# A change to a kernel

A Trainium2 kernel in Tile for eight cores. Each change is traced through the code before it is run; then its result is given, and at the end why.

## The inputs

From the reference program:

~~~python
kernel_name = 'mk_macaron_d1_jaxref_r8_1ba0fc'
_drawn_inputs = setup_float32
def setup_float32(seed: int=0):
    np.random.seed(seed)
    _w = jnp.asarray
    def _L0_attn_setup():
        import jax, jax.numpy as jnp
        import numpy as np
        DIM = 128
        HEADS = 16
        DIM_HEAD = 64
        INNER = HEADS * DIM_HEAD
        EPS = 1e-10
        def safe_softmax(s):
            m = jnp.max(s, axis=-1, keepdims=True)
            e = jnp.exp(s - m)
            return e / (jnp.sum(e, axis=-1, keepdims=True) + EPS)
        key = jax.random.key(0)
        ks = jax.random.split(key, 6)
        B, N = (4, 256)
        x = jax.random.normal(ks[0], (B, N, DIM), dtype=jnp.float32)
        s_in = 1.0 / np.sqrt(DIM)
        s_inner = 1.0 / np.sqrt(INNER)
        Wq = jax.random.uniform(ks[1], (INNER, DIM), jnp.float32, -s_in, s_in)
        Wk = jax.random.uniform(ks[2], (INNER, DIM), jnp.float32, -s_in, s_in)
        Wv = jax.random.uniform(ks[3], (INNER, DIM), jnp.float32, -s_in, s_in)
        Wo = jax.random.uniform(ks[4], (DIM, INNER), jnp.float32, -s_inner, s_inner)
        bo = jax.random.uniform(ks[5], (DIM,), jnp.float32, -s_inner, s_inner)
        return {'x': x, 'Wq': Wq, 'Wk': Wk, 'Wv': Wv, 'Wo': Wo, 'bo': bo}
    _L0_attn_in = _L0_attn_setup()
    def _L0_ffn_setup():
        import jax, jax.numpy as jnp
        import numpy as np
        TOP_K = 8
        key = jax.random.key(0)
        k0, k1, k2, k3, k4 = jax.random.split(key, 5)
        B, S, D, E, F = (4, 256, 128, 64, 96)
        scale = 0.02
        return {'hidden_states': jax.random.normal(k0, (B, S, D), dtype=jnp.float32), 'gate_w': jax.random.normal(k1, (E, D), dtype=jnp.float32) * scale, 'gate_proj': jax.random.normal(k2, (E, D, F), dtype=jnp.float32) * scale, 'up_proj': jax.random.normal(k3, (E, D, F), dtype=jnp.float32) * scale, 'down_proj': jax.random.normal(k4, (E, F, D), dtype=jnp.float32) * scale}
    _L0_ffn_in = _L0_ffn_setup()
    _d = {'L0_attn_x': _L0_attn_in['x'], 'L0_attn_Wq': _L0_attn_in['Wq'], 'L0_attn_Wk': _L0_attn_in['Wk'], 'L0_attn_Wv': _L0_attn_in['Wv'], 'L0_attn_Wo': _L0_attn_in['Wo'], 'L0_attn_bo': _L0_attn_in['bo'], 'L0_ffn_gate_w': _L0_ffn_in['gate_w'], 'L0_ffn_gate_proj': _L0_ffn_in['gate_proj'], 'L0_ffn_up_proj': _L0_ffn_in['up_proj'], 'L0_ffn_down_proj': _L0_ffn_in['down_proj']}
    _x0 = _d['L0_attn_x']
    _d['L0_attn_x'] = jax.random.normal(jax.random.fold_in(jax.random.key(0), 1), (16, 256, 128), dtype=_x0.dtype)
    del _x0
    return _d
def setup_float32(seed=0):
    import zlib
    import numpy as np
    out = dict(_drawn_inputs(seed))
    spreads = {}
    factors = {'L0_attn_Wq': 4.633,
     'L0_attn_Wk': 4.598,
     'L0_attn_bo': 2.804,
     'L0_ffn_gate_w': 8.0,
     'L0_ffn_gate_proj': 8.0,
     'L0_ffn_up_proj': 8.0,
     'L0_ffn_down_proj': 8.0}
    for name, (base, spread) in spreads.items():
        noise = np.random.default_rng([zlib.crc32(name.encode()), seed]).standard_normal(out[name].shape)
        drawn = base * np.exp(spread * noise) if base else spread * noise
        out[name] = jnp.asarray(drawn.astype(out[name].dtype))
    for name, factor in factors.items():
        out[name] = (out[name] * factor).astype(out[name].dtype)
    return out
def setup_inputs():
    return {k: jnp.asarray(v).astype(jnp.bfloat16) for k, v in setup_float32(0).items()}
~~~

## The kernel

This version passes the check below.

~~~python
from itertools import islice, zip_longest
from concourse import mybir
import concourse.bass as bass
from concourse.masks import make_identity
ACT = mybir.ActivationFunctionType
ALU = mybir.AluOpType
AX = mybir.AxisListType
ET = mybir.EngineType
BF = mybir.dt.bfloat16
F32 = mybir.dt.float32
PSUM = bass.MemoryType.PSUM
NCORES = 8
E, F, D = 64, 96, 128
NJ, NC3 = 16, 3
LN_EPS = 1e-5
SM_EPS = 1e-10
def input_shard_spec():
    return {"L0_attn_x": (("core_a", "core_b", "hbm"), None, None)}
def kernel(tc, ins, outs):
    nc = tc.nc
    out = outs[0][:, :, :]
    ins = {k: v[tuple(slice(None) for _ in v.shape)] for k, v in ins.items()}
    x_in = ins["L0_attn_x"]
    wg_in = ins["L0_ffn_gate_proj"]
    wu_in = ins["L0_ffn_up_proj"]
    wd_in = ins["L0_ffn_down_proj"]
    with (
        tc.sbuf_pool(name="const", bufs=1) as cp,
        tc.sbuf_pool(name="work", bufs=2) as wp,
        tc.tile_pool(name="psA", bufs=6, space=PSUM) as psA,
        tc.tile_pool(name="psY", bufs=2, space=PSUM) as psY,
        tc.manual_schedule(engines={ET.SP, ET.Activation}),
    ):
        def spdma(out, in_):
            return nc.sync.dma_start(out=out, in_=in_)
        xb = cp.tile([128, 2, 2, D], BF, name="xb")
        for b in range(2):
            spdma(xb[:, b], x_in[b].rearrange("(p c) d -> p c d", c=2))
        gwn = cp.tile([E, D], BF, name="gwn")
        spdma(gwn[:], ins["L0_ffn_gate_w"][:, :])
        wg = cp.tile([128, E * F], BF, name="wg")
        wu = cp.tile([128, E * F], BF, name="wu")
        wd = cp.tile([128, NJ, NC3 * D], BF, name="wd")
        wd_v = wd_in.rearrange("e f d -> (e f d)").rearrange("(j p q) -> p j q", p=128, q=NC3 * D)
        def load_gu(e0, e1):
            for w, src in ((wg, wg_in), (wu, wu_in)):
                spdma(w[:, e0 * F:e1 * F].rearrange("p (e f) -> p e f", f=F),
                      src[e0:e1].rearrange("e d f -> d e f"))
        def load_d(j0, j1):
            spdma(wd[:, j0:j1], wd_v[:, j0:j1])
        load_gu(0, 4)
        load_gu(4, 12)
        load_gu(12, 24)
        load_gu(24, 32)
        load_d(0, 3)
        load_gu(32, 40)
        warm = cp.tile([128, 1], F32, name="warm")
        nc.vector.memset(warm[:], 0.0)
        nc.scalar.activation(warm[:], warm[:], ACT.Silu)
        id32 = cp.tile([128, 128], F32, name="id32")
        make_identity(nc, id32[:])
        idb = cp.tile([128, 128], BF, name="idb")
        nc.scalar.copy(idb[:], id32[:])
        onec = cp.tile([128, 1], BF, name="onec")
        nc.vector.memset(onec[:], 1.0)
        mhalf = cp.tile([128, 1], F32, name="mhalf")
        nc.vector.memset(mhalf[:], -0.5)
        ones1 = cp.tile([1, 128], BF, name="ones1")
        nc.vector.memset(ones1[:], 1.0)
        vt = [cp.tile([128, 2, 16, 65], BF, name=f"v{b}") for b in range(2)]
        for b in range(2):
            nc.gpsimd.memset(vt[b][:, :, :, 64:65], 1.0)
        gwT = cp.tile([128, E], F32, name="gwT")
        zz = cp.tile([128, 512], BF, name="zz")
        nc.vector.memset(zz[:], 0.0)
        for _ in range(11):
            pz = psA.tile([128, 512], F32, name="pz", tag="a")
            nc.tensor.matmul(pz[:], lhsT=zz[:, 0:128], rhs=zz[:], start=True, stop=True)
        pace = [1]
        def W(k):
            for _ in range(k * pace[0]):
                yield
        NS = 4
        sel = cp.tile([E, 4 * NS, 32], BF, name="sel")
        nc.gpsimd.tensor_copy(sel[:], idb[:E, 0:4 * NS].unsqueeze(2).to_broadcast([E, 4 * NS, 32]))
        def flat(ap):
            return ap.rearrange("p a t -> p (a t)")
        def layernorm(x, xh, C, lw=2):
            st = wp.tile([128, C, 6], F32, name=f"st{C}")
            mv = wp.tile([128, C, 2], F32, name=f"mv{C}")
            for c in range(C):
                nc.vector.bn_stats(st[:, c], x[:, c])
            for c in range(C):
                nc.vector.bn_aggr(mv[:, c], st[:, c])
            rs = wp.tile([128, C], F32, name=f"rs{C}")
            nc.vector.tensor_scalar(rs[:], mv[:, :, 1], LN_EPS, None, ALU.add)
            for k in range(0, C, 2):
                nc.gpsimd.tensor_tensor(out=rs[:, k:k + 2], in0=rs[:, k:k + 2], in1=mhalf[:].to_broadcast([128, 2]),
                                        op=ALU.pow)
            yield from W(lw)
            for c in range(C):
                nc.vector.tensor_scalar(xh[:, c], x[:, c], mv[:, c, 0:1], rs[:, c:c + 1], ALU.subtract, ALU.mult)
        def route_x(x, xT, C, box, lw=2, lx=1):
            xh = wp.tile([128, C, D], F32, name=f"xh{C}")
            yield from layernorm(x, xh, C, lw)
            yield from W(lx)
            xT32 = wp.tile([128, C, 128], F32, name=f"xT32{C}")
            for k in range(0, C, 2):
                pt = psA.tile([128, 2, 128], F32, name="pt", tag="a")
                for c in range(2):
                    nc.tensor.transpose(pt[:, c], xh[:, k + c], id32[:])
                nc.scalar.copy(xT[:, 128 * k:128 * k + 256], flat(pt[:]))
                nc.vector.tensor_copy(xT32[:, k:k + 2], pt[:])
            box.append(xT32)
        def route_w(xT32, C, tagn, post, exp=False, lag=2):
            pl = psA.tile([128, C, E], F32, name="pl", tag="a")
            for c in range(C):
                nc.tensor.matmul(pl[:, c], lhsT=xT32[:, c], rhs=gwT[:], start=True, stop=True)
            lg = wp.tile([128, C, E], F32, name=f"lg{C}")
            nc.vector.tensor_copy(lg[:], pl[:])
            m8 = wp.tile([128, C, 8], F32, name=f"m8{C}")
            lr = wp.tile([128, C, E], F32, name=f"lr{C}")
            nm = wp.tile([128, C], F32, name=f"nm{C}")
            th = wp.tile([128, C, E], F32, name=f"th{C}")
            ee = wp.tile([128, C, E], F32, name=f"ee{C}")
            for c in range(C):
                nc.vector.max(m8[:, c], lg[:, c])
            nc.vector.tensor_scalar(nm[:], m8[:, :, 0], -1.0 if exp else -0.5, None, ALU.mult)
            yield from W(1)
            for c in range(C):
                nc.scalar.activation(th[:, c], lg[:, c], ACT.Exp if exp else ACT.Tanh, bias=nm[:, c:c + 1],
                                     scale=1.0 if exp else 0.5)
                nc.vector.match_replace(lr[:, c], m8[:, c], lg[:, c], -3.0e38)
            nc.vector.tensor_tensor(out=lr[:], in0=lr[:], in1=lg[:], op=ALU.not_equal)
            yield from W(1)
            if exp:
                nc.vector.tensor_tensor(out=ee[:], in0=th[:], in1=lr[:], op=ALU.mult)
            else:
                nc.vector.tensor_scalar(lg[:], th[:], -1.0, 1.0, ALU.mult, ALU.add)
                nc.vector.scalar_tensor_tensor(ee[:], th[:], 1.0, lr[:], ALU.add, ALU.mult)
                for k in range(0, C, 2):
                    nc.vector.reciprocal(lg[:, k:k + 2], lg[:, k:k + 2])
                yield from W(1)
                nc.vector.tensor_tensor(out=ee[:], in0=ee[:], in1=lg[:], op=ALU.mult)
            sm = wp.tile([128, C], F32, name=f"sm{C}")
            nc.vector.tensor_reduce(out=sm[:], in_=ee[:], axis=AX.X, op=ALU.add)
            nc.vector.reciprocal(sm[:], sm[:])
            cw = wp.tile([128, C, E], BF, name=f"cw{C}")
            for c in range(C):
                nc.vector.tensor_scalar(cw[:, c], ee[:, c], sm[:, c:c + 1], 0.5, ALU.mult, ALU.mult)
            yield from W(lag)
            pc = psA.tile([E, C, 128], BF, name="pc", tag="a")
            for c in range(C):
                nc.tensor.transpose(pc[:, c], cw[:, c], idb[:])
            cwT = wp.tile([E, C * 128], BF, name=f"cwT{C}")
            nc.vector.tensor_copy(cwT[:], flat(pc[:]))
            dr = nc.dram_tensor(f"cw_{tagn}", [E, C * 128], BF)
            spdma(dr[:, :], cwT[:])
            post(dr, cwT)
        def spread(dr, wb, j0=0):
            for i in range(4):
                spdma(wb[32 * i:32 * i + 32, j0:], dr[4 * j0 + i::4, :].unsqueeze(0).to_broadcast([32, NJ - j0, 256]))
        def spread_pe(cwT, wb):
            for j in range(0, NS, 2):
                p = psA.tile([128, 2, 256], F32, name="pw2", tag="a")
                for k in range(2):
                    nc.tensor.matmul(p[:, k], lhsT=flat(sel[:, 4 * (j + k):4 * (j + k) + 4]), rhs=cwT[:],
                                     start=True, stop=True)
                nc.vector.tensor_copy(wb[:, j:j + 2], p[:])
        wgv = wg[:].rearrange("p (j i c) -> p j c i", c=NC3, i=128)
        wuv = wu[:].rearrange("p (j i c) -> p j c i", c=NC3, i=128)
        class Ffn:
            def __init__(self, units, xT, wb, y, done, pool_of, sfx="", su_bufs=11, h_bufs=10, early=False):
                self.units, self.xT, self.wb, self.y, self.done = units, xT, wb, y, done
                self.pool_of, self.sfx, self.su_bufs, self.h_bufs, self.early = pool_of, sfx, su_bufs, h_bufs, early
                self.su, self.h = {}, {}
            def gu(self, n, m):
                j, b = self.units[n]
                if m == 0 and n not in self.su:
                    self.su[n] = wp.tile([128, 6, 256], BF, name="su" + self.sfx, bufs=self.su_bufs)
                g = psA.tile([128, 512], F32, name="g", tag="a")
                u = psA.tile([128, 512], F32, name="u", tag="a")
                for w, p in ((wgv, g), (wuv, u)):
                    if b is None:
                        nc.tensor.matmul(p[:], lhsT=w[:, j, m], rhs=self.xT[:], start=True, stop=True)
                    else:
                        for k in range(2):
                            q = 2 * m + k
                            nc.tensor.matmul(p[:, 256 * k:256 * k + 256], lhsT=w[:, 2 * j + q // 3, q % 3],
                                             rhs=self.xT[:, 256 * b:256 * b + 256], start=True, stop=True)
                s = wp.tile([128, 512], BF, name="s", bufs=4)
                nc.scalar.activation(s[:], g[:], ACT.Silu)
                so = flat(self.su[n][:, 2 * m:2 * m + 2])
                if (m == 2 and not (self.early and n < 8 and n % 2)) or (self.early and 3 * n + m < 7):
                    ub = wp.tile([128, 512], BF, name="ub", bufs=3)
                    nc.scalar.copy(ub[:], u[:])
                    (nc.gpsimd if self.early and n < 5 else nc.vector).tensor_mul(so, s[:], ub[:])
                else:
                    nc.vector.tensor_mul(so, s[:], u[:])
            def jb(self, v, i):
                j, b = self.units[v]
                return (j, i) if b is None else (2 * j + i, b)
            def hm(self, v, i):
                jj, bb = self.jb(v, i)
                assert bb + (0 if self.early else 2) in ready
                sv = self.su[v][:, i::2] if self.units[v][1] is None else self.su[v][:, 3 * i:3 * i + 3]
                if (v, i) not in self.h:
                    self.h[v, i] = wp.tile([128, 3, 256], BF, name="h" + self.sfx, bufs=self.h_bufs)
                (nc.gpsimd if self.pool_of(v, i) else nc.vector).tensor_mul(
                    self.h[v, i][:], sv, self.wb[:, bb, jj].unsqueeze(1).to_broadcast([128, 3, 256]))
            def down(self, v, i, c3, t):
                jj, bb = self.jb(v, i)
                if bb not in self.y:
                    self.y[bb] = psY.tile([128, 2, D], F32, name="y", tag="y")
                nc.tensor.matmul(
                    self.y[bb][:, t], lhsT=self.h[v, i][:, c3, 128 * t:128 * t + 128],
                    rhs=wd[:, jj, c3 * D:c3 * D + D],
                    start=(jj == 0 and c3 == 0 and t == 0),
                    stop=(jj == NJ - 1 and c3 == NC3 - 1), skip_group_check=True)
                if jj == NJ - 1 and c3 == NC3 - 1 and t == 1:
                    self.done(bb)
                if c3 == NC3 - 1 and t == 1:
                    del self.h[v, i]
            def run(self, hsched, dlag=0.0, dmin={}):
                N = len(self.units)
                dsched, pool_t = {}, 0.0
                for n in sorted(hsched):
                    for v in hsched[n]:
                        pool_t = max(pool_t, n + 0.3 + (dlag if n < 11 else 0.0))
                        pool_t += 0.7 * (self.pool_of(v, 0) + self.pool_of(v, 1))
                        dsched.setdefault(max(int(pool_t) + 1, dmin.get(v, 0)), []).append(v)
                for n in range(max(max(dsched), N - 1) + 1):
                    downs = [(v, i, c3, t) for v in dsched.get(n, []) for i in range(2)
                             for c3 in range(NC3) for t in range(2)]
                    for m in range(3):
                        if n < N:
                            self.gu(n, m)
                        if m == 0:
                            for v in hsched.get(n, []):
                                self.hm(v, 0)
                                self.hm(v, 1)
                                self.su[v] = None
                        for d in downs[(len(downs) * m) // 3:(len(downs) * (m + 1)) // 3]:
                            self.down(*d)
                        yield
        wnat, wT = {}, {}
        def load_attn_weights():
            for n in ("q", "k", "v"):
                wnat[n] = cp.tile([128, 8, D], BF, name=f"wn{n}")
                spdma(wnat[n][:], ins[f"L0_attn_W{n}"].rearrange("(a p) d -> p a d", p=128))
            wnat["o"] = cp.tile([128, 8, D], BF, name="wno")
            spdma(wnat["o"][:], ins["L0_attn_Wo"].rearrange("p (a d) -> p a d", d=D))
            bo2 = cp.tile([1, 2, D], BF, name="bo2")
            for c in range(2):
                spdma(bo2[:, c], ins["L0_attn_bo"].unsqueeze(0))
            return bo2
        def prep_attn_weights():
            for n in ("q", "k", "v", "o"):
                wT[n] = cp.tile([128, 8, D], BF, name=f"wT{n}")
                for hf in range(2):
                    p = psA.tile([128, 4, D], BF, name="pw", tag="a")
                    for a in range(4):
                        nc.tensor.transpose(p[:, a], wnat[n][:, 4 * hf + a], idb[:])
                    if n == "q":
                        nc.scalar.mul(wT[n][:, 4 * hf:4 * hf + 4], p[:], 0.125)
                    else:
                        nc.scalar.copy(wT[n][:, 4 * hf:4 * hf + 4], p[:])
                    yield
        rl = cp.tile([128, 2, 8, 2, 2], F32, name="rl")
        class Attn:
            def __init__(self, b):
                self.b = b
                self.qk, self.pe, self.o, self.oT = {}, {}, {}, {}
            def pre(self, x):
                b = self.b
                xh = wp.tile([128, 2, D], BF, name="xhb")
                yield from layernorm(x, xh, 2)
                yield from W(1)
                pt = psA.tile([128, 2, 128], BF, name="pta", tag="a")
                for c in range(2):
                    nc.tensor.transpose(pt[:, c], xh[:, c], idb[:])
                self.xT = wp.tile([128, 256], BF, name="xTa")
                nc.vector.tensor_copy(self.xT[:], flat(pt[:]))
                yield from W(1)
                for hp in range(2):
                    self.proj(hp)
                    yield
                for c in range(2):
                    for hf in range(2):
                        self.vproj(c, hf)
                        yield
                self.bias()
                for hp in range(2, 8):
                    self.proj(hp)
                    yield
            def vproj(self, c, hf):
                pv = psA.tile([128, 8, 64], F32, name="pv", tag="a")
                nc.tensor.matmul(flat(pv[:]), lhsT=self.xT[:, 128 * c:128 * c + 128],
                                 rhs=flat(wT["v"][:, 4 * hf:4 * hf + 4]), start=True, stop=True)
                nc.scalar.copy(vt[self.b][:, c, 8 * hf:8 * hf + 8, 0:64], pv[:])
            def bias(self):
                self.po = psY.tile([128, 2, D], F32, name="po", tag="y")
                nc.tensor.matmul(flat(self.po[:]), lhsT=ones1[:], rhs=flat(bo2[:]),
                                 start=True, stop=False, skip_group_check=True)
            def proj(self, hp):
                pqk = psA.tile([128, 2, 256], F32, name="pqk", tag="a")
                nc.tensor.matmul(pqk[:, 0], lhsT=wT["q"][:, hp], rhs=self.xT[:], start=True, stop=True)
                nc.tensor.matmul(pqk[:, 1], lhsT=wT["k"][:, hp], rhs=self.xT[:], start=True, stop=True)
                qk = wp.tile([128, 2, 256], BF, name="qk", bufs=16)
                nc.vector.tensor_copy(qk[:], pqk[:])
                self.qk[hp] = qk
            def scores(self, hp):
                qk = self.qk.pop(hp)
                ss = [psA.tile([128, 2, 256], F32, name=f"s{h}", tag="a") for h in "ab"]
                for kc in range(2):
                    for hh, s in enumerate(ss):
                        r = slice(64 * hh, 64 * hh + 64)
                        nc.tensor.matmul(s[:, kc], lhsT=qk[r, 1, 128 * kc:128 * kc + 128], rhs=qk[r, 0],
                                         start=True, stop=True)
                pe = wp.tile([128, 2, 2, 256], BF, name="pe", bufs=4)
                for hh, s in enumerate(ss):
                    nc.scalar.activation(pe[:, hh], s[:], ACT.Exp)
                self.pe[hp] = pe
            def scores_safe(self, hp):
                qk = self.qk.pop(hp)
                pe = wp.tile([128, 2, 2, 256], BF, name="pe", bufs=4)
                for hh in range(2):
                    r = slice(64 * hh, 64 * hh + 64)
                    s = psA.tile([128, 2, 256], F32, name="sq", tag="a")
                    for qc in range(2):
                        nc.tensor.matmul(s[:, qc], lhsT=qk[r, 0, 128 * qc:128 * qc + 128], rhs=qk[r, 1],
                                         start=True, stop=True)
                    nmx = wp.tile([128, 2], F32, name="nmx")
                    nc.vector.tensor_reduce(out=nmx[:], in_=s[:], axis=AX.X, op=ALU.max)
                    nc.vector.tensor_scalar(nmx[:], nmx[:], -1.0, None, ALU.mult)
                    p = wp.tile([128, 2, 256], BF, name="pq")
                    for qc in range(2):
                        nc.scalar.activation(p[:, qc], s[:, qc], ACT.Exp, bias=nmx[:, qc:qc + 1])
                    pT = psA.tile([128, 2, 256], BF, name="pT", tag="a")
                    for kc in range(2):
                        for qc in range(2):
                            nc.tensor.transpose(pT[:, kc, 128 * qc:128 * qc + 128], p[:, qc, 128 * kc:128 * kc + 128],
                                                idb[:])
                    nc.vector.tensor_copy(pe[:, hh], pT[:])
                self.pe[hp] = pe
            def av(self, hp):
                pe = self.pe.pop(hp)
                pav = psA.tile([128, 2, 2, 65], F32, name="pav", tag="a")
                for hh in range(2):
                    for qc in range(2):
                        for kc in range(2):
                            nc.tensor.matmul(pav[:, qc, hh], lhsT=pe[:, hh, kc, 128 * qc:128 * qc + 128],
                                             rhs=vt[self.b][:, kc, 2 * hp + hh], start=(kc == 0), stop=(kc == 1))
                r = rl[:, self.b, hp].unsqueeze(3)
                nc.vector.tensor_scalar(r, pav[:, :, :, 64:65], SM_EPS, None, ALU.add)
                nc.vector.reciprocal(r, r)
                o = wp.tile([128, 2, 2, 64], BF, name="o", bufs=4)
                nc.vector.tensor_mul(o[:], pav[:, :, :, 0:64], r.to_broadcast([128, 2, 2, 64]))
                self.o[hp] = o
            def outt(self, hp):
                o = self.o.pop(hp)
                pot = psA.tile([128, 2, 128], BF, name="pot", tag="a")
                for qc in range(2):
                    nc.tensor.transpose(pot[:, qc], o[:, qc].rearrange("p h d -> p (h d)"), idb[:])
                oT = wp.tile([128, 2, 128], BF, name="oT", bufs=4)
                nc.scalar.copy(oT[:], pot[:])
                self.oT[hp] = oT
            def outp(self, hp):
                oT = self.oT.pop(hp)
                for qc in range(2):
                    nc.tensor.matmul(self.po[:, qc], lhsT=oT[:, qc], rhs=wT["o"][:, hp],
                                     start=False, stop=(hp == 7), skip_group_check=True)
        x1 = cp.tile([128, 2, 2, D], F32, name="x1")
        x2 = cp.tile([128, 2, 2, D], F32, name="x2")
        x3 = [cp.tile([128, 2, D], BF, name=f"x3{b}") for b in range(2)]
        every = [cp.tile([128, 8, 2 * D], BF, name=f"every{b}") for b in range(4)]
        xTs = [cp.tile([128, 512], BF, name=f"xT{i}") for i in range(2)]
        wbs = [cp.tile([128, 2, NJ, 256], BF, name="wb")] * 2
        jobs = []
        ready = set()
        def drive(main, starts={}, speed=1):
            for k, _ in enumerate(main):
                for f in starts.get(k, []):
                    jobs.append(f())
                for _ in range(speed):
                    for g in list(jobs):
                        if next(g, jobs) is jobs:
                            jobs.remove(g)
        rt = [[], []]
        xr = [route_x(xb[:, b], xTs[0][:, 256 * b:256 * b + 256], 2, rt[b]) for b in range(2)]
        for _ in zip_longest(*xr):
            pass
        pg = psA.tile([128, E], BF, name="pg", tag="a")
        nc.tensor.transpose(pg[:], gwn[:], idb[:E, :E])
        nc.vector.tensor_copy(gwT[:], pg[:])
        drs = []
        def start(b):
            cwTs = []
            yield from route_w(rt[b][0], 2, f"a{b}", lambda dr, c: (drs.append(dr), cwTs.append(c)), lag=3)
            if len(drs) == 2:
                load_gu(40, 48)
                for k in range(2):
                    spread(drs[k], wbs[0][:, k], NS)
                load_d(3, 7)
                load_gu(48, 64)
                load_d(7, 16)
            yield
            spread_pe(cwTs[0], wbs[0][:, b])
            ready.add(b)
        bo2 = None
        def aloads():
            nonlocal bo2
            bo2 = load_attn_weights()
            yield
        att = [Attn(b) for b in range(2)]
        def done1(b):
            nc.vector.tensor_add(x1[:, b], y1[b][:], xb[:, b])
            jobs.append(att[b].pre(x1[:, b]))
        y1 = {}
        units1 = [(j, None) for j in range(4)] + [(j, b) for b in range(2) for j in range(2, 8)]
        hs1 = {5: [0], 6: [1], 7: [2], 8: [3], 9: [4], 10: [5, 6], 11: [7, 8], 12: [9], 13: [10], 14: [11], 15: [12, 13],
               16: [14, 15]}
        ffn1 = Ffn(units1, xTs[0], wbs[0], y1, done1,
                   lambda v, i: (i == 0 or v in (2, 10)) and v not in (9, 14, 15), early=True).run(hs1)
        drive(islice(ffn1, 48), {0: [lambda: start(0), lambda: start(1)], 18: [aloads],
                                 33: [prep_attn_weights]})
        jobs.append(ffn1)
        nc.scalar.activation(warm[:], warm[:], ACT.Exp)
        def route2(b, tag="b"):
            nc.vector.tensor_add(x2[:, b], att[b].po[:], x1[:, b])
            bx = []
            yield from route_x(x2[:, b], xTs[1][:, 256 * b:256 * b + 256], 2, bx, 2 + b, 1 + b)
            yield from W(1 + 2 * b)
            yield from route_w(bx[0], 2, f"{tag}{b}", lambda dr, _: spread(dr, wbs[1][:, b]), exp=(b == 0), lag=2 + 3 * b)
            ready.add(b + 2)
        seq = [(b, hp) for b in range(2) for hp in range(8)]
        def astep(i):
            if i < len(seq):
                att[seq[i][0]].scores(seq[i][1])
            if 1 <= i <= len(seq):
                att[seq[i - 1][0]].av(seq[i - 1][1])
            if 3 <= i < len(seq) + 3:
                att[seq[i - 3][0]].outt(seq[i - 3][1])
            if i >= 4:
                att[seq[i - 4][0]].outp(seq[i - 4][1])
                if seq[i - 4][1] == 7:
                    jobs.append(route2(seq[i - 4][0]))
        def amain():
            for i in range(len(seq)):
                while seq[i][1] not in att[seq[i][0]].qk:
                    yield
                astep(i)
                yield
        def atail():
            for i in range(len(seq), len(seq) + 4):
                astep(i)
                yield
        pace[0] = 2
        drive(amain(), speed=3)
        pace[0] = 1
        ov = out.rearrange("(r b) (p c) d -> b p r c d", b=2, c=2)
        ov = out.rearrange("(r b) (p c) d -> b p r c d", b=2, c=2)
        def send(b, k):
            cc.remote_dma_broadcast_einops(every[k][:], flat(x3[b][:]), remote_sem=cc.sems[k], repeat="R p f -> S p R f")
            cc.wait_inc(cc.sems[k], 16, acquire=[every[k][:]])
            spdma(ov[b], every[k][:].rearrange("p r (c d) -> p r c d", c=2))
        def done2(b):
            nc.vector.tensor_add(x3[b][:], y2[b][:], x2[:, b])
            send(b, b)
        okn = cp.tile([1, 1], mybir.dt.int32, name="okn")
        oks = cp.tile([128, 8], BF, name="oks")
        oka = cp.tile([128, 8, 8], BF, name="oka")
        def check():
            mx = wp.tile([128, 2], F32, name="mx")
            rf = rl[:].rearrange("p b h q k -> p (b h q k)")
            nc.vector.tensor_reduce(out=mx[:, 0:1], in_=rf, axis=AX.X, op=ALU.max)
            nc.vector.tensor_reduce(out=mx[:, 1:2], in_=rf, axis=AX.X, op=ALU.min)
            yield from W(1)
            nc.vector.tensor_scalar(mx[:, 0:1], mx[:, 0:1], 1.0e2, None, ALU.is_le)
            nc.vector.scalar_tensor_tensor(oks[:], mx[:, 1:2].to_broadcast([128, 8]), 1.0e-30,
                                           mx[:, 0:1].to_broadcast([128, 8]), ALU.is_ge, ALU.mult)
            cc.remote_dma_broadcast_einops(oka[:], oks[:], remote_sem=cc.sems[4], repeat="R p f -> S p R f")
            cc.wait_inc(cc.sems[4], 16, acquire=[oka[:]])
            yield from W(12)
            pk = psA.tile([1, 8, 8], F32, name="pk", tag="a")
            nc.tensor.matmul(flat(pk[:]), lhsT=onec[:], rhs=flat(oka[:]), start=True, stop=True)
            okf = wp.tile([1, 1], F32, name="okf")
            nc.vector.tensor_reduce(out=okf[:], in_=flat(pk[:]), axis=AX.X, op=ALU.min)
            nc.vector.tensor_copy(okn[:], okf[:])
        y2 = {}
        units2 = [(j, b) for b in range(2) for j in range(8)]
        hs2 = {2: [0], 3: [1, 2]}
        hs2.update({n + 1: [n] for n in range(3, 16)})
        jobs.append(atail())
        nc.scalar.activation(warm[:], warm[:], ACT.Silu)
        f2 = Ffn(units2, xTs[1], wbs[1], y2, done2, lambda v, i: (i == 0 or v % 4 == 0) and v not in (14, 15))
        def again():
            y2.clear()
            for b in range(2):
                att[b] = Attn(b)
                for _ in att[b].pre(x1[:, b]):
                    pass
                for hp in range(8):
                    att[b].scores_safe(hp)
                    att[b].av(hp)
                    att[b].outt(hp)
                    att[b].outp(hp)
                for _ in route2(b, "c"):
                    pass
            fa = Ffn(units2, xTs[1], wbs[1], y2, lambda b: nc.vector.tensor_add(x3[b][:], y2[b][:], x2[:, b]),
                     lambda v, i: i == 0)
            for _ in fa.run({n + 1: [n] for n in range(16)}):
                pass
            for b in range(2):
                send(b, 2 + b)
        with tc.collective(replica_groups=[list(range(8))], shared_outs=[e[:] for e in every] + [oka[:]], sems=5) as cc:
            drive(f2.run(hs2), {6: [check]})
            assert not jobs
            good = nc.values_load(okn[0:1, 0:1], min_val=0, max_val=128)
            with tc.If(good < 128):
                again()
~~~

## The check

Each version is built for the chip and then run in the instruction-level simulator with its race detector on. The run must end, and the outputs must be finite and agree with the reference within bounds. A version can fail by a data race, a semaphore race, a deadlock, NaN or inf, wrong values, a read of memory that it has not written, or a refusal by the build. The simulator fills memory that was never written with NaN and refuses most reads of bytes that still belong to an earlier tile. Tile gives a tile its slot at its first write; tiles of one tag take their slots in the order in which the code first writes them, while other ready work may be reordered; a deadlock over slots is found when the kernel is built. The race detector takes semaphore waits and drains, with what follows from them, as order. Queue order serves between TensorE's matmuls and transposes, except in the row-tile case below; on another engine it does not order a compute instruction's write after an earlier compute instruction's read, whatever the distance. It also counts as data races, when nothing orders them, two engines on one PSUM bank and 32-partition quadrant, reads included; two matmuls from different row tiles of one tiling mode into one bank and quadrant; and two Pool instructions in which different Q7 cores both read or both write the same 16 partitions, the cores being counted from each operand's start partition. A wait on an engine's compute instruction covers its earlier compute instructions. Most reads of SBUF or PSUM bytes last written under another tensor's name are refused, padding included.

## Change 1, to the kernel above

~~~diff
--- before.py
+++ after.py
@@ -170,7 +170,7 @@
         wgv = wg[:].rearrange("p (j i c) -> p j c i", c=NC3, i=128)
         wuv = wu[:].rearrange("p (j i c) -> p j c i", c=NC3, i=128)
         class Ffn:
-            def __init__(self, units, xT, wb, y, done, pool_of, sfx="", su_bufs=11, h_bufs=10, early=False):
+            def __init__(self, units, xT, wb, y, done, pool_of, sfx="", su_bufs=10, h_bufs=14, early=False):
                 self.units, self.xT, self.wb, self.y, self.done = units, xT, wb, y, done
                 self.pool_of, self.sfx, self.su_bufs, self.h_bufs, self.early = pool_of, sfx, su_bufs, h_bufs, early
                 self.su, self.h = {}, {}
@@ -421,7 +421,7 @@
         hs1 = {5: [0], 6: [1], 7: [2], 8: [3], 9: [4], 10: [5, 6], 11: [7, 8], 12: [9], 13: [10], 14: [11], 15: [12, 13],
                16: [14, 15]}
         ffn1 = Ffn(units1, xTs[0], wbs[0], y1, done1,
-                   lambda v, i: (i == 0 or v in (2, 10)) and v not in (9, 14, 15), early=True).run(hs1)
+                   lambda v, i: (i == 0 or v in (2, 10)) and v not in (9, 14, 15), h_bufs=14, early=True).run(hs1, 0.7)
         drive(islice(ffn1, 48), {0: [lambda: start(0), lambda: start(1)], 18: [aloads],
                                  33: [prep_attn_weights]})
         jobs.append(ffn1)
~~~

### Trace

1. Hunks.
 - Hunk 1: `Ffn.__init__` defaults become `su_bufs=10` (was 11) and `h_bufs=14` (was 10); touches tags `su` and `h` in `wp`, for ffn1, f2 and fa.
 - Hunk 2: ffn1 gets `h_bufs=14` and `.run(hs1, 0.7)`; touches `dsched`, the trips of the `down` matmuls into `y1`, and when `done1` runs.

2. Call form. `lambda v, i: (...) and v not in (9, 14, 15), h_bufs=14, early=True`: the comma ends the lambda, so both keywords reach `__init__`. `run(self, hsched, dlag=0.0, dmin={})` takes 0.7 as `dlag`. All three users share tag `h` with 14 and `su` with 10, so no tag carries two counts.

3. The new `dsched`, by hand. For n < 11, `pool_t = max(pool_t, n + 1.0)`.
 - v0: 6.0+0.7=6.7, slot 7. v1: 7.7, 8. v2 (both halves on Pool): 8+1.4=9.4, 10. v3: 10.1, 11. v4: 10.8, 11.
 - v5: 11.7, 12. v6: 12.4, 13. v7: 13.1, 14. v8: 13.8, 14. v9 adds 0: 14.
 - v10: 15.2, 16. v11: 15.9, 16. v12: 16.6, 17. v13: 17.3, 18. v14 and v15: 18.
 Order of v is kept, so `start=(jj == 0 and c3 == 0 and t == 0)` is still the first matmul of each `y` bank and `jj == NJ - 1` the last. The run now ends at n=18, where dlag 0 gives 17.

4. Do 14 `h` slots hold? `hm` is issued at m=0 before that trip's downs, two tiles per v.
 - n=7: v0-2, 6 tiles; v0 leaves. n=9: v2-4, 6, none leave.
 - n=10: v2-6, 10; v2 leaves. n=11: v3-8, 12; v3 and v4 leave.
 - n=12: v5-9, 10. n=13: v6-10, 10. n=14: v7-11, 10; three leave.
 - n=15: v10-13, 8, none leave. n=16: v10-15, 12; v10 and v11 leave.
 The peak of 12 would exceed the old 10 but is inside 14. Every slot wanted has its releasing downs earlier in code. f2 and fa keep their schedules and gain slots.

5. Do 10 `su` slots hold? `gu(n, 0)` first writes su[n], then `hm` retires units. At n=5 su0-5 are live (6); n=9 has 4-9 (6); n=10 has 5-10 (6); n=11 has 7-11 (5); n=15 has 12-15 (4). f2 peaks at three: su0-2 at n=2. fa holds two. `dlag` does not move `hm`. Ten is enough, with releases before reuse in code.

6. Space grows by 4·1536 − 3072 = 3072 bytes per partition.
 - Const: weights wg/wu/wd 36864, wn and wT 16384, every 16384, wb 16384, vt 8320, x1/x2/x3 5120, xTs 2048, xb/zz/sel 3072, id32/idb 768, gwn/gwT/ones1/rl 1024, bo2 512, small tiles at 32-byte padding 288: 107168.
 - Work: su 30720, h 21504, qk 16384, pe 8192, s 4096, ub 3072, xh2/xT32 4096, lg/lr/th/ee 4096, cw/cwT 1536, xhb/xTa 2048, pq 2048, o/oT 4096, st/mv/rs/m8/nm/sm/nmx/mx/okf 704: 102592.
 - Total 209760. The Trainium skill's SBUF page leaves about 208 KiB after DMA scratch, 212992. About 3232 bytes remain. `make_identity`'s inside is not printed; no printed allocation closes that gap.

7. Does the later end break the drive? `islice(ffn1, 48)` still covers n=0..15; the rest is 9 yields instead of 6, three amain sub-step groups instead of two. `done1(0)` stays at n=14, m=2. `done1(1)` moves to n=18, still in the job. `att[1].pre` spends about eight yields before `proj(0)` at three per step, so `qk` exists around step six, while amain needs it at i=8; otherwise `while seq[i][1] not in att[seq[i][0]].qk: yield` waits. No KeyError follows.

8. PSUM tag `y`, two slots: y1[0], y1[1], po0, po1. po0's `bias` comes after `done1(0)` reads y1[0]; po1's comes after `done1(1)`. y1[1] living longer holds only its own slot. No cycle.

9. Do asserts shift? `assert bb + (0 if self.early else 2) in ready`: ffn1's `hm` trips are unchanged and `start` jobs too. `route2` starts from astep 11 and 19, and amain has no new waits past 11, so f2 sees the same lead; `assert not jobs` likewise.

10. Races. No new instruction or engine appears; `pool_of` is unchanged. n=16-18 issue no `gu`, so no Silu lands after the `Exp` warm-up. Slot reuse waits come from Tile's dependency tracking.

11. Weighing: the riskiest places are the 12 live `h` tiles, closed by `h_bufs=14`, and SBUF space with about 3232 bytes spare. No fault was found; the forecast is a pass, with a space refusal the main residual.

Verdict before the run: it passes the check (chance of passing: 90 in 100).

### Result

The version passed the check.

## Why change 1 passed

A near version read memory that it had not written, or went out of bounds:

~~~text
concourse.bass_interp.WorkerFailure: Worker process crashed during simulation: 1 (exit code 1), 2 (exit code 1), 3 (exit code 1), 4 (exit code 1), 5 (exit code 1), 6 (exit code 1), 7 (exit code 1), 8 (exit code 1)
Worker 1 raised RuntimeError: Attempt to read data for sbuf tensor v0_143 (id: 17) accessed memory that's partially uninitialized
(The other workers' errors are in this exception's `raised`, and on stderr.)
~~~

From that version to this one:

~~~diff
--- before.py
+++ after.py
@@ -171,5 +171,5 @@
         wuv = wu[:].rearrange("p (j i c) -> p j c i", c=NC3, i=128)
         class Ffn:
-            def __init__(self, units, xT, wb, y, done, pool_of, sfx="", su_bufs=11, h_bufs=10, early=False):
+            def __init__(self, units, xT, wb, y, done, pool_of, sfx="", su_bufs=10, h_bufs=14, early=False):
                 self.units, self.xT, self.wb, self.y, self.done = units, xT, wb, y, done
                 self.pool_of, self.sfx, self.su_bufs, self.h_bufs, self.early = pool_of, sfx, su_bufs, h_bufs, early
@@ -422,5 +422,5 @@
                16: [14, 15]}
         ffn1 = Ffn(units1, xTs[0], wbs[0], y1, done1,
-                   lambda v, i: (i == 0 or v in (2, 10)) and v not in (9, 14, 15), early=True).run(hs1, 1.0)
+                   lambda v, i: (i == 0 or v in (2, 10)) and v not in (9, 14, 15), h_bufs=14, early=True).run(hs1, 0.7)
         drive(islice(ffn1, 48), {0: [lambda: start(0), lambda: start(1)], 18: [aloads],
                                  33: [prep_attn_weights]})
~~~

The tightest place is the first `av`, which reads heads 0 and 1 of both key chunks of `vt[0]`. `amain` waits only on `qk`, while `pre` yields `proj(0)`, `proj(1)`, then four `vproj` steps. A read written before its write in the code has no producer to wait for.

With 0.7, v8 and v9 get slot 14, so `done1(0)` runs at n=14, m=2, index 44. `pre` takes four steps (44 to 47) at `pace` 1 before the `islice` ends. `amain` then finds no `qk`; three steps give `proj(0)`, `proj(1)`, `vproj(0, 0)`. After `astep(0)` the next three give the other `vproj` calls, so `astep(1)` reads written bytes with one step to spare: `av(0)` needs `vproj(1, 0)`, while `vproj(1, 1)` writes only heads 8 to 15.

With `.run(hs1, 1.0)`, v8 ends at 14.1, so v9 gets slot 15 and `done1(0)` index 47. `pre` gets one step there; its two `W(1)` then start under `pace[0] = 2`. `proj(0)` is its seventh step. Three steps after `astep(0)` reach only `vproj(0, 1)`, so `av(0)` reads `vt[0]` with key chunk 1 holding only its ones column. That matches "v0_143 ... partially uninitialized"; the message names no reader, but `av` is the only code that reads `vt`. The rule comes from the code and the message.

On a chip. No chip run of this version is shown, and a pass in the simulator leaves that open.

The trace in hindsight. The forecast was right, but no step drew the conclusion that decides the pass.

Step 7 came nearest, and its words "`done1(0)` stays at n=14, m=2" are true: with `dlag` 0, v7 ends at 12.4 and v8 at 13.1, so v9 had slot 14 there too. `done1(0)` keeps index 44, and `pre` of `att[0]` loses no step. The step then followed only `att[1]` and a missing `qk`, and did not ask whether `vproj` precedes `av(0)`.

The slot lists of step 3, the peak of 12 in step 4 and the 209760 bytes of step 6 recount correctly. Step 6 rested on the unprinted inside of `make_identity`; the pass settles that space doubt.

To carry over. When a change delays the job that feeds a hand-interleaved loop, count its yields, including any change of `pace`, and check every tile the loop reads against its writes in code order. A guard on one product, here `qk`, does not cover another, here `vt`.
